# A change to a kernel

A Trainium2 kernel in Tile. Each change is traced through the code before it is run; then its result is given, and at the end why.

## The inputs

From the reference program:

~~~python
kernel_name = 'mk_gnn_preln_d1_gnn_r8_ca77dd'
_drawn_inputs = setup_inputs
def setup_inputs(seed: int=0):
    np.random.seed(seed)
    _w = jnp.asarray
    def _rec_inputs():
        import jax
        import jax.numpy as jnp
        _gk = jax.random.key(seed)
        x = -0.000202 + 1 * jax.random.normal(jax.random.fold_in(_gk, 1), (6250, 128), jnp.float32)
        src = jax.random.randint(jax.random.fold_in(_gk, 2), (200000,), 0, 6250, jnp.int32)
        dst = jnp.minimum((6250 * jax.random.uniform(jax.random.fold_in(_gk, 3), (200000,)) ** 2.0).astype(jnp.int32), 49999)
        _o = jnp.argsort(dst, stable=True)
        src = src[_o]
        dst = dst[_o]
        edge_attr_20 = jax.random.uniform(jax.random.fold_in(_gk, 11), (200000, 20), jnp.float32, 0.0, 1)
        edge_weight1 = jax.random.uniform(jax.random.fold_in(_gk, 13), (200000, 1), jnp.float32, 0.0, 1)
        return (x, src, dst, edge_attr_20, edge_weight1)
    x, src, dst, edge_attr_20, edge_weight1 = _rec_inputs()
    def _L0_gnn_setup():
        import jax, jax.numpy as jnp
        import numpy as np
        N_ATOMS = 6250
        N_PAIRS = 200000
        F = 128
        NF = 128
        RBF = 20
        LOG2 = float(np.log(2.0))
        def shifted_softplus(x):
            return jax.nn.softplus(x) - LOG2
        key = jax.random.key(seed)
        ks = jax.random.split(key, 12)
        inv = lambda n: 1.0 / np.sqrt(n)
        return {'atomic_embedding': jax.random.normal(ks[0], (N_ATOMS, F), jnp.float32), 'pair_indices': jax.random.randint(ks[1], (2, N_PAIRS), 0, N_ATOMS, jnp.int32), 'f_ij': jax.random.uniform(ks[2], (N_PAIRS, RBF), jnp.float32), 'f_ij_cutoff': jax.random.uniform(ks[3], (N_PAIRS, 1), jnp.float32), 'W_in': jax.random.normal(ks[4], (F, NF), jnp.float32) * inv(F), 'W_f1': jax.random.normal(ks[5], (RBF, NF), jnp.float32) * inv(RBF), 'b_f1': jnp.zeros((NF,), jnp.float32), 'W_f2': jax.random.normal(ks[6], (NF, NF), jnp.float32) * inv(NF), 'b_f2': jnp.zeros((NF,), jnp.float32), 'W_o1': jax.random.normal(ks[7], (NF, F), jnp.float32) * inv(NF), 'b_o1': jnp.zeros((F,), jnp.float32), 'W_o2': jax.random.normal(ks[8], (F, F), jnp.float32) * inv(F), 'b_o2': jnp.zeros((F,), jnp.float32)}
    _L0_gnn_all = _L0_gnn_setup()
    _L0_gnn_in = {k: v for k, v in _L0_gnn_all.items() if k in ('W_in', 'W_f1', 'b_f1', 'W_f2', 'b_f2', 'W_o1', 'b_o1', 'W_o2', 'b_o2')}
    del _L0_gnn_all
    return {'x': x, 'src': src, 'dst': dst, 'edge_attr_20': edge_attr_20, 'edge_weight1': edge_weight1, 'L0_gnn_W_in': _L0_gnn_in['W_in'], 'L0_gnn_W_f1': _L0_gnn_in['W_f1'], 'L0_gnn_b_f1': _L0_gnn_in['b_f1'], 'L0_gnn_W_f2': _L0_gnn_in['W_f2'], 'L0_gnn_b_f2': _L0_gnn_in['b_f2'], 'L0_gnn_W_o1': _L0_gnn_in['W_o1'], 'L0_gnn_b_o1': _L0_gnn_in['b_o1'], 'L0_gnn_W_o2': _L0_gnn_in['W_o2'], 'L0_gnn_b_o2': _L0_gnn_in['b_o2']}
def setup_inputs(seed=0):
    import zlib
    import numpy as np
    out = dict(_drawn_inputs(seed))
    spreads = {'L0_gnn_b_f1': (0.0, 0.1),
     'L0_gnn_b_f2': (0.0, 0.1),
     'L0_gnn_b_o1': (0.0, 0.1),
     'L0_gnn_b_o2': (0.0, 0.1)}
    factors = {}
    for name, (base, spread) in spreads.items():
        noise = np.random.default_rng([zlib.crc32(name.encode()), seed]).standard_normal(out[name].shape)
        drawn = base * np.exp(spread * noise) if base else spread * noise
        out[name] = jnp.asarray(drawn.astype(out[name].dtype))
    for name, factor in factors.items():
        out[name] = (out[name] * factor).astype(out[name].dtype)
    return out
~~~

## The kernel

This version passes the check below. Parts that the changes do not touch are left out, as marked.

~~~python
from contextlib import ExitStack
import concourse.bass as bass
import concourse.tile as tile
from concourse import mybir
from concourse._compat import with_exitstack
F32 = mybir.dt.float32
BF16 = mybir.dt.bfloat16
I32 = mybir.dt.int32
I16 = mybir.dt.int16
F16 = mybir.dt.float16
AF = mybir.ActivationFunctionType
ALU = mybir.AluOpType
AX = mybir.AxisListType
PSUM = bass.MemoryType.PSUM
DRAM = bass.MemoryType.DRAM
SP = mybir.EngineType.SP
EPS = 1e-5
P = 128
SC = 1024
SEG = 512
GRP = 16
CAP = 32
OVC = 64
SLOTS = GRP * CAP + OVC
# ... lines 25 to 33 stand in the diff
LCAP = 7
ZK = 120
GK = 126
PREP_GAP = 9
TAIL_AHEAD = 5
WIN = 21
# ... lines 40 to 46 left out
TREL, TC, TLOC, TGRP = 120, 121, 124, 125
ZMAX = 60.0
@with_exitstack
def tile_gnn(ctx: ExitStack, tc: tile.TileContext, x, fB, fG, cT, cG, srcT, srcr, dstr, dstG, win_, wf1, bf1c, wf2, bias,
# ... lines 51 to 53 left out
    NP = x.shape[0]
    NB, RB, BE = fB.shape
    EP = NB * BE
# ... lines 57 to 59 left out
    NSC = EP // SC
    HALF = NSC // 2
    spread = big(NSC)
    NCH = -(-n_edges // P)
    NQ = -(-NCH // 4)
    NPT = NP // P
    groups = node_groups(NP)
    tgroups = [(g * 512, min(4, (NP - g * 512) // P)) for g in range(-(-NP // 512))]
# ... lines 68 to 70 left out
    GN = NP // GRP
# ... lines 72 to 75 left out
    kinds = plan(NQ)
    NI = len(kinds)
    dq, d = {}, 0
# ... lines 79 to 81 left out
    splain = [q for q in range(NI) if kinds[q] == "S"]
    plain = {q: n for n, q in enumerate(splain)}
    mpq = [q for q in range(NI) if kinds[q] == "G"]
# ... lines 85 to 92 stand in the diff
    LB, LE = listed(NS) if spread else (0, 0)
    CE = min(128, EP // P) if spread else EP // P
    CB = min(4 * NS + 64, EP // P) if spread else 0
    lend = splain[LE - 1] if LE else 0
# ... lines 97 to 108 left out
    cp = ctx.enter_context(tc.tile_pool(name="cp", bufs=1))
    dp = ctx.enter_context(tc.tile_pool(name="dp", bufs=1, space=DRAM))
    edge = ctx.enter_context(ExitStack())
    ld = edge.enter_context(tc.tile_pool(name="ld", bufs=3))
    wk = edge.enter_context(tc.tile_pool(name="wk", bufs=2))
    sp_ = edge.enter_context(tc.tile_pool(name="sp", bufs=4))
    ps = edge.enter_context(tc.tile_pool(name="ps", bufs=2, space=PSUM))
    accs = []
    for k in range(NACC):
        a_ = dp.tile([ACC_R + LR, P], F32, name=f"acc{k}")
        accs.append(a_)
    tab = dp.tile([NP * 3, P], BF16, name="tab")
    reld = dp.tile([NSC, SC], BF16, name="reld")
# ... lines 122 to 127 stand in the diff
    fmax = cp.tile([P, NBS + 2 * len(rounds)], F32, name="fmax")
    zcol = cp.tile([P, 4], F32, name="zcol")
    loads = {}
# ... lines 131 to 137 stand in the diff
    bf = wk.tile([P, P], F32, tag="dg", name="bf", bufs=1)
    bo2b = cp.tile([P, P], F32, name="bo2b")
    bo1_sb = cp.tile([P, 1], F32, name="bo1_sb")
    nbo1 = cp.tile([P, 1], F32, name="nbo1")
    srcT_sb = cp.tile([P, EP // P], I16, name="srcT_sb")
# ... lines 143 to 147 left out
    iotw = cp.tile([P, GN // 2 + SLOTS], F16, name="iot")
    iot = iotw[:, GN // 2:]
# ... lines 150 to 167 stand in the diff
    wgt2 = con[:, 2:3]
    trash = con[:, 3:4]
# ... lines 170 to 172 left out
    rowg = con[:, 16:17]
# ... lines 174 to 182 left out
    def rows(t, o, T):
        n = min(T, 2)
        return t[o:o + T * P, :].rearrange("(h p t) f -> p h (t f)", p=P, t=n)
    def wide(t, T):
        return t.rearrange("p (h t) f -> p h (t f)", t=min(T, 2))
    def nodes(t, o, T):
# ... lines 189 to 204 stand in the diff
        nc.vector.tensor_scalar(var[:, :T], mv[:, :T, 1], EPS, None, op0=ALU.add)
        pst[g] = {"mv": mv, "var": var}
    def prep_rs0(g):
        T = groups[g][1]
# ... lines 209 to 212 left out
    def prep_norm(g):
        o, T = groups[g]
        rs = wk.tile([P, 4], F32, tag="rs", name="rs", bufs=1)
        r0 = pst[g]["r0"]
        nc.vector.tensor_tensor(rs[:, :T], r0[:, :T], r0[:, :T], op=ALU.mult)
        nc.vector.tensor_tensor(rs[:, :T], rs[:, :T], pst[g]["var"][:, :T], op=ALU.mult)
        nc.vector.tensor_scalar(rs[:, :T], rs[:, :T], -0.5, 1.5, op0=ALU.mult, op1=ALU.add)
# ... lines 220 to 226 stand in the diff
        T = groups[g][1]
        hps = ps.tile([P, 4, P], F32, tag="B", name="hps", bufs=4)
        for t in range(T):
            nc.tensor.transpose(hps[:, t, :], pst[g]["xn"][:, t, :], idt)
        pst[g]["hps"] = hps
    def prep_relu(g):
        T = groups[g][1]
# ... lines 234 to 237 left out
        T = groups[g][1]
        xps = ps.tile([P, 4, P], F32, tag="B", name="xps", bufs=4)
# ... lines 240 to 243 left out
        T = groups[g][1]
# ... lines 245 to 248 left out
        T = groups[g][1]
# ... lines 250 to 253 left out
        T = groups[g][1]
        nc.scalar.copy(pst[g]["x3"][:, :T, 1], pst[g]["rm"][:, :T])
    def prep_x3(g):
        o, T = groups[g]
# ... lines 258 to 262 left out
        o, T = groups[g]
# ... lines 264 to 267 left out
        t_ = ld.tile([P, FE], F32, tag="fb", name="fb", bufs=2)
# ... lines 269 to 287 left out
    def load_s(k):
        qs = splain[2 * k:2 * k + 2]
# ... lines 290 to 305 left out
    def windows(q):
        s, j = divmod(dq[q], 2)
        _, regs = nc.values_load_multi_w_load_instructions(
            base_i[s % HALF:s % HALF + 1, s // HALF, 2 * j:2 * j + 2], engines=[SP], min_val=0, max_val=caps[s],
# ... lines 310 to 316 stand in the diff
    def s1_pe(q):
        z = ps.tile([P, 512], F32, tag="A", name="z", bufs=4)
        if kinds[q] == "S":
# ... lines 320 to 322 left out
            nc.tensor.matmul(z, wsg[:ZK], mp[q]["tb"][:ZK], start=True, stop=True)
# ... lines 324 to 334 left out
    def s1_oh(q):
# ... lines 336 to 338 left out
        if j == 0:
            rb = loads[k][1]
            oh = wk.tile([P, 512], BF16, tag="oh", name="oh")
# ... lines 342 to 346 left out
    def sb_load(k):
        qs = splain[2 * k:2 * k + 2]
        t_ = ld.tile([P, 2 * SEG], I16, tag="sb", name="sb", bufs=3)
# ... lines 350 to 360 left out
    def s1_eq(q):
# ... lines 362 to 364 left out
        eq = wk.tile([P, 4, P], F32, tag="eq", name="eq", bufs=3)
# ... lines 366 to 372 left out
    def l_eq(k):
        n = 2 * k
        eq = wk.tile([P, 8, P], BF16, tag="eq", name="eql", bufs=3)
# ... lines 376 to 378 left out
    def l_count(g):
        t = ps.tile([P, 512], F32, tag="B", name="lcnt", bufs=4)
        for k in range(2):
            eq = lst.pop(("eq", 2 * g + k))
# ... lines 383 to 401 left out
        t = ps.tile([P, 512], F32, tag="B", name="lpre", bufs=4)
# ... lines 403 to 407 left out
        row = sp_.tile([P, 4 * SW], F32, tag="lrow", name="lrow", bufs=1)
        nc.vector.tensor_scalar(row, j, pre, None, op0=ALU.add)
        oh = sp_.tile([P, P + LCAP + 1], BF16, tag="loh", name="loh", bufs=1)
        nc.vector.tensor_scalar(oh[:, :P + LCAP], iotl, pre, None, op0=ALU.is_equal)
        bad = sp_.tile([P, 4 * SW], F32, tag="lbad", name="lbad", bufs=1)
        nc.vector.tensor_scalar(bad, row, float(P), None, op0=ALU.is_gt)
        nc.vector.scalar_tensor_tensor(bad, j, float(LCAP), bad, op0=ALU.is_gt, op1=ALU.max)
        nc.vector.tensor_scalar(row, row, float(l_base(w) - 1), None, op0=ALU.add)
        nc.vector.scalar_tensor_tensor(j, row, trash, bad, op0=ALU.subtract, op1=ALU.mult)
        nc.vector.tensor_tensor(row, row, j, op=ALU.subtract)
        nc.vector.tensor_tensor(row, row, dup, op=ALU.mult)
# ... lines 419 to 426 left out
        t = wk.tile([P, 4 * SW], BF16, tag="pr", name="lsel", bufs=1)
# ... lines 428 to 435 left out
        t = ps.tile([P, 512], F32, tag="B", name="lid", bufs=4)
        oh, two = lst.pop(("oh", w)), lst.pop(("two", w))
# ... lines 438 to 444 left out
        t_ = wk.tile([P, NACC, P], F32, tag="pt", name="lm")
# ... lines 446 to 452 left out
        dg = wk.tile([P, P], F32, tag="h", name="ldg", bufs=1)
# ... lines 454 to 456 left out
        eq = wk.tile([P, P], F32, tag="dg", name="leq", bufs=1)
        nc.vector.tensor_scalar(eq, mp["L", j].pop("row")[:, :P], idl[:, j:j + 1], None, op0=ALU.is_equal)
        mp["L", j]["eq"] = eq
    def l_sum(j):
        t = ps.tile([P, 512], F32, tag="B", name="lsum", bufs=4)
        for k in range(NACC):
            nc.tensor.matmul(t[:, :P], mp["L", j]["eq"], lst["m", j][:, k], start=(k == 0), stop=(k == NACC - 1))
        nc.tensor.matmul(t[:, P:P + 1], mp["L", j]["eq"], wgt, start=True, stop=True)
# ... lines 465 to 472 left out
        nc.vector.scalar_tensor_tensor(jd[:, 1:2], mp["L", j]["os"][:, P:P + 1], wgt2, jd[:, 0:1], op0=ALU.is_lt,
                                       op1=ALU.mult)
# ... lines 475 to 478 left out
        xg = ps.tile([P, 4, P], F32, tag="A", name="xg", bufs=4)
        W = ps.tile([P, 4, P], F32, tag="A", name="W", bufs=4)
# ... lines 481 to 487 left out
                nc.tensor.matmul(xg[:, c, :], st[q]["oh"][a:a + NR, c * P:(c + 1) * P], wn[a:a + NR, c // 2, :],
                                 start=True, stop=True)
# ... lines 490 to 494 left out
                    nc.tensor.matmul(xg[:, c, :], oh[:GK, c * P:(c + 1) * P], mp[q]["wg"][:GK], start=True, stop=True)
# ... lines 496 to 500 left out
                    nc.tensor.matmul(xg[h:h + OVC, k // 2, :], oh[:GK, k * OVC:(k + 1) * OVC], mp[g]["wg"][:GK],
                                     start=True, stop=True)
# ... lines 503 to 536 left out
            pp = ps.tile([P, 2, 256], F32, tag="B", name="pp", bufs=4)
# ... lines 538 to 540 left out
                    nc.tensor.matmul(pp[:, c, :129], st[q]["eq"][:, k, :], m[:, k, :129], start=True, stop=True)
            st[q]["p"].append(pp)
    def s3_copy(q, h):
        n = min(2, xchunks(q) - 2 * h)
        if h == 0:
            st[q]["s"] = sp_.tile([P, 4, 132], F32, tag="s", name="s")
# ... lines 547 to 582 left out
    def scatter(s, ji, rows=ACC_R):
        k = acc_of(sc_n[0])
        sc_n[0] += 1
        nc.gpsimd.indirect_dma_start(out=accs[k][:rows, :], out_offset=bass.IndirectOffsetOnAxis(ap=ji, axis=0), in_=s,
                                     in_offset=None, compute_op=ALU.add)
# ... lines 588 to 615 stand in the diff
        o = ps_t.rearrange("p (j c) -> p j c", c=4 * w)
# ... lines 617 to 619 left out
    def rank_count(r):
        n = rk[r]["n"]
        t = ps.tile([P, 512], F32, tag="B", name="rkp", bufs=4)
        before_me(t[:, :n * GRP], rk[r]["G"].rearrange("p x g -> p (x g)"), GRP)
# ... lines 624 to 635 stand in the diff
        t = ps.tile([P, 512], F32, tag="B", name="rko", bufs=4)
        before_me(t[:, :rk[r]["n"]], rk[r]["ov"], 1)
        rk[r]["po"] = t
    def rank_slot(r):
# ... lines 640 to 660 stand in the diff
                                    op0=ALU.is_equal)
        mp.setdefault(q, {})["pm"] = pm
# ... lines 663 to 708 stand in the diff
        return 4 * min(4, len(rounds[r]) - 4 * h)
    gf = {}
# ... lines 711 to 717 stand in the diff
        k = NBS + 2 * r + h
        nc.vector.tensor_reduce(fmax[:, k:k + 1], gf[r, h]["f"][:, :hn(r, h)], axis=AX.XY, op=ALU.max,
# ... lines 720 to 722 left out
        t_ = wk.tile([P, 16, P], BF16, tag="ged", name="ged")
# ... lines 724 to 735 left out
    def g_4(r, h):
        n = hn(r, h)
        t_ = gf[r, h]["ged"]
        nc.vector.tensor_tensor(t_[:, :n, 5 * RB:6 * RB], gf[r, h].pop("fr")[:, :n], t_[:, :n, 3 * RB:4 * RB],
# ... lines 740 to 748 stand in the diff
        ed = inputs_of(q)
        for c in range(4):
            nc.tensor.matmul(t, ed[:, c], mp[q]["pm"][:, c, :GRP * CAP], start=(c == 0), stop=(c == 3))
        mp[q]["q"] = t
    def perm_out(q):
        tb = wk.tile([P, 512], BF16, tag="tb", name="tb", bufs=2)
# ... lines 755 to 761 stand in the diff
            ed = inputs_of(p)
            for c in range(4):
                nc.tensor.matmul(t[:, h * OVC:(h + 1) * OVC], ed[:, c], mp[p]["pm"][:, c, GRP * CAP:], start=(c == 0),
# ... lines 765 to 784 stand in the diff
        mp[q]["col"] = t
        if q in xqi:
# ... lines 787 to 795 stand in the diff
        eng = nc.vector.tensor_copy if q in xqi else nc.scalar.copy
        eng(cg.rearrange("p c k -> p (c k)"), mp[q].pop("col")[:, :16])
        mp[q]["cg"] = cg
    def x_eq(q):
        n = xchunks(q)
        cg = mp[q]["cg"]
        eq = wk.tile([P, 4, P], F32, tag="eq", name="eq", bufs=3)
# ... lines 803 to 808 left out
        t = ps.tile([P, 512], F32, tag="B", name="orow", bufs=4)
        nc.tensor.matmul(t[:, :P], onesf, mp[q]["dg"], start=True, stop=True)
# ... lines 811 to 817 left out
    def part_1(q):
        pr = wk.tile([P, 4, 3, P], BF16, tag="mst", name="mst", bufs=PARTS)
        nc.scalar.copy(pr[:, :, 0], high(st[q]["m"]))
        mp[q]["ms"] = pr
    def part_r(q):
        r = wk.tile([P, 4, P], F32, tag="xc", name="pr", bufs=3)
        m = st[q]["m"]
        nc.vector.tensor_tensor(r, m, high(m), op=ALU.subtract)
        st[q]["r"] = r
# ... lines 827 to 838 stand in the diff
    def unit_pe(r, s):
        ts = []
# ... lines 841 to 847 stand in the diff
                    v = slice(g * CAP, (g + 1) * CAP)
                    nc.tensor.matmul(ts[g][:, :GN], mp[q]["ms"][v, s, k], mp[q]["oh"][v],
                                     start=(q == qs[0] and k == 0), stop=(q == qs[-1] and k == 2))
# ... lines 851 to 878 left out
        t_ = ld.tile([P, 4 * CQ], F32, tag="cb", name="cb", bufs=2)
# ... lines 880 to 882 left out
        t_ = wk.tile([P, b - a], I32, tag="mst", name="srci", bufs=PARTS)
# ... lines 884 to 891 left out
    with tc.manual_schedule():
# ... lines 893 to 927 left out
        for gx_ in gxs:
# ... lines 929 to 938 stand in the diff
            nc.vector.tensor_copy(p[:, 0], src)
            nc.vector.tensor_tensor(r, src, p[:, 0], op=ALU.subtract)
# ... lines 941 to 946 left out
        def rel(s, lo, hi, tag, **kw):
# ... lines 948 to 952 left out
            rel_f = wk.tile([HALF, hi - lo], F32, tag="ged" if s == 0 else "eq", name="rel_f", bufs=2 if s == 0 else 3)
# ... lines 954 to 994 left out
        for i in range(2):
            m_ = cp.tile([P, 4, 132], F32, name=f"m{i}")
# ... lines 997 to 1003 stand in the diff
        nc.vector.tensor_copy(seli, tsel.to_broadcast([P, P]))
        nc.vector.tensor_copy(selc[:, 2:3], tsel)
        nc.vector.tensor_copy(selc[:, 1:2], idt[:, TLOC:TLOC + 1])
# ... lines 1007 to 1017 left out
        def at(i, point, fn, *a):
            hooks.setdefault((i, point), []).append((fn, a))
        def run(i, point):
            for fn, a in hooks.pop((i, point), []):
                fn(*a)
# ... lines 1023 to 1080 left out
        mid = clear(NI // 2, busy) - 6 if spread else 0
# ... lines 1082 to 1086 left out
        def late_bias():
# ... lines 1088 to 1090 left out
            bps = ps.tile([P, 4, P], F32, tag="B", name="bps", bufs=4)
# ... lines 1092 to 1102 left out
            t_ = ps.tile([P, 512], F32, tag="B", name="gps", bufs=4)
# ... lines 1104 to 1112 left out
            t_ = ps.tile([P, 512], F32, tag="B", name="lps", bufs=4)
# ... lines 1114 to 1122 left out
        def r0_tp(g):
            T = tgroups[g][1]
            tp = ps.tile([P, 4, P], F32, tag="B", name="rtp", bufs=4)
            for t in range(T):
                nc.tensor.transpose(tp[:, t, :], pst["r", g][:, t, :], idt)
            pst["p", g] = tp
        def r0_add(g):
# ... lines 1130 to 1140 stand in the diff
            at(k, "PE2", bound_sum)
            at(k + 1, "D0", bound_max)
            k = clear(NI - 1, busy)
# ... lines 1144 to 1146 left out
        else:
            for fn in (bound_abs, bound_sum, bound_max):
                at(0, "D0", fn)
            for fn in (large_own, large_any, large_all):
                at(NI + 1, "D0", fn)
# ... lines 1152 to 1160 stand in the diff
            r0_at = i
            at(i - 2, "L", r0_load, g)
            at(i, "PE2", r0_tp, g)
            at(i + 1, "D0", r0_add, g)
# ... lines 1165 to 1185 stand in the diff
                at(t - 6, "D2", g_4, r, h)
                at(t - 5, "A1", g_5, r, h)
        for k in range(1, -(-NS // 2)):
# ... lines 1189 to 1223 left out
        if LE:
            for k in range(NACC):
                for j in range(ZL):
                    at((0, 3, 6, 9)[k] + j + 1, "L", zero_list, k, j)
        for q in mpq:
            at(q - 5, "L", load_g, q)
# ... lines 1230 to 1249 stand in the diff
            at(k, "PE2", s3_pe, q)
            at(k + 1, "A0", s3_copy, q, 0)
            at(k + 1, "A0", s3_copy, q, 1)
            at(k + 1, "DM", s3_idx, q)
# ... lines 1254 to 1272 stand in the diff
                s1_oh(i)
            run(i, "D1")
# ... lines 1275 to 1288 left out
            if 0 <= i - 4 < NI and plainq(i - 4):
                s3_ji(i - 4)
# ... lines 1291 to 1296 stand in the diff
            if 0 <= i - 3 < NI and plainq(i - 3):
                s3_idx(i - 3)
# ... lines 1299 to 1317 left out
    nc.vector.tensor_reduce(dmax, dropT, axis=AX.X, op=ALU.max)
# ... lines 1319 to 1321 left out
    fps = ps.tile([1, 8], F32, tag="A", name="fps", bufs=4)
# ... lines 1323 to 1332 left out
    with tc.For_i(0, redo, 1):
# ... lines 1334 to 1341 left out
        with tc.For_i(0, trips, 1) as ci:
# ... lines 1343 to 1365 left out
            ft = wk.tile([P, P], BF16, tag="oh", name="fft")
# ... lines 1367 to 1390 left out
            z = ps.tile([P, P], F32, tag="A", name="fz", bufs=4)
# ... lines 1392 to 1398 left out
            W = ps.tile([P, P], F32, tag="A", name="fW", bufs=4)
# ... lines 1400 to 1404 left out
            eq = wk.tile([P, P], F32, tag="eq", name="feq", bufs=3)
            nc.vector.tensor_tensor(eq, sb, scol.to_broadcast([P, P]), op=ALU.is_equal)
            pp = ps.tile([P, 132], F32, tag="B", name="fpp", bufs=4)
            nc.tensor.matmul(pp[:, :129], eq, m[:, :129], start=True, stop=True)
            s = wk.tile([P, P], F32, bufs=1, tag="dg", name="fs")
# ... lines 1410 to 1418 left out
    la = ctx.enter_context(tc.tile_pool(name="la", bufs=TAIL_AHEAD + 2))
    tk = ctx.enter_context(tc.tile_pool(name="tk", bufs=3))
    pt = ctx.enter_context(tc.tile_pool(name="pt", bufs=2, space=PSUM))
    with tc.manual_schedule():
        tl = {}
        TG = len(tgroups)
# ... lines 1425 to 1468 left out
        def t_y(g):
# ... lines 1470 to 1472 left out
            tl[g]["y"] = y
        def t_out(g):
# ... lines 1475 to 1481 stand in the diff
                n = min(T, 2)
                for h in range(T // n):
# ... lines 1484 to 1487 left out
                                          y[:full, h * n:(h + 1) * n])
                    if rest:
# ... lines 1490 to 1495 stand in the diff
        for j in range(-1, TG + 4):
            if TAIL_AHEAD <= j + TAIL_AHEAD < TG:
# ... lines 1498 to 1514 left out
def sorted_quads(nq):
    qs, q = [], MP0
    while q < nq - MPEND:
        qs.append(q)
        q += MPGAPS[(len(qs) - 1) % len(MPGAPS)]
# ... lines 1520 to 1534 stand in the diff
def listed(ns):
# ... lines 1536 to 1543 stand in the diff
    return i
def node_groups(n):
# ... lines 1546 to 1548 left out
    return n_sc >= 64
# ... lines 1550 to 1557 stand in the diff
def prep_end(g):
    busy = all_busy(8 * PREP_GAP * (g + 8))
    return clear(prep_start(g) + 2, busy) + 1
def base_caps(n, n_sc):
    groups = node_groups(n)
    kinds = plan(2 * n_sc)
    at, d, s = {}, 0, []
# ... lines 1565 to 1575 left out
    ends = [prep_end(g) for g in range(len(groups))] if big(n_sc) else []
# ... lines 1577 to 1594 left out
    be = 4 * SC
# ... lines 1596 to 1636 left out
    idt = np.eye(P).astype(np.float32)
# ... lines 1638 to 1660 left out
def kernel(**inputs):
# ... lines 1662 to 1667 left out
    for name, a in _layout(inputs).items():
        a = np.ascontiguousarray(a)
        arrays[f"in_{name}_dram"] = a
        args.append(nc.dram_tensor(f"in_{name}_dram", a.shape, mybir.dt.from_np(a.dtype), kind="ExternalInput").ap())
    args.append(nc.dram_tensor("out_0_dram", (n_nodes, P), F32, kind="ExternalOutput").ap())
# ... lines 1673 to 1676 left out
~~~

## The check

Each version is built for the chip and then run in the instruction-level simulator with its race detector on. The run must end, and the outputs must be finite and agree with the reference within bounds. A version can fail by a data race, a semaphore race, a deadlock, NaN or inf, wrong values, a read of memory that it has not written, or a refusal by the build. The simulator fills memory that was never written with NaN and refuses most reads of bytes that still belong to an earlier tile. Tile gives a tile its slot at its first write; tiles of one tag take their slots in the order in which the code first writes them, while other ready work may be reordered; a deadlock over slots is found when the kernel is built.

## Change 1, to the kernel above

~~~diff
--- before.py
+++ after.py
@@ -25,9 +25,11 @@
 MP0 = 8
 MPGAPS = (2, 2, 2, 2, 2, 2, 2, 3)
 MPEND = 1
-RND = 8
-PARTS = 11
-UNITS = (3, 7, 9, 11)
+BAT = 8
+RND = 12
+PARTS = 16
+BULK = 4
+MAGIC = 12582912.0
 SW = 16
 LEARLY = 8
 LLATE = 16
@@ -85,8 +87,10 @@
     mpi = {q: n for n, q in enumerate(mpq)}
     xqs = [q for q in range(NI) if kinds[q] == "X"]
     xqi = {q: n for n, q in enumerate(xqs)}
-    rounds = [mpq[r:r + RND] for r in range(0, len(mpq), RND)]
-    units = unit_its(rounds)
+    rounds = [mpq[r:r + BAT] for r in range(0, len(mpq), BAT)]
+    urounds = [mpq[r:r + RND] for r in range(0, len(mpq), RND)]
+    uslots = unit_slots(rounds, urounds)
+    units = {i for us in uslots for i in us}
     busy = grouped_its(rounds) | units
     NS = len(splain)
     NBS = -(-NS * SEG // BE)
@@ -122,6 +126,7 @@
     src16 = dp.tile([NSC, SC], I16, name="src16")
     fsd = dp.tile([NBS, 3, RB * BE], BF16, name="fsd")
     fone = dp.tile([3, RB, P], BF16, name="fone")
+    rowd = dp.tile([len(kinds), 512], BF16, name="rowd")
     base_d = dp.tile([NSC, SC // WSEG], I32, name="base_d")
     dropd = dp.tile([P, EP // P], BF16, name="dropd")
     con = cp.tile([P, 20], F32, name="con")
@@ -131,7 +136,6 @@
     st = {}
     fst = {}
     idt = cp.tile([P, P], F32, name="idt")
-    x_sb = cp.tile([P, NPT, P], F32, name="x_sb")
     win_sb = cp.tile([P, P], F32, name="win_sb")
     w1f = wk.tile([K1, P], F32, tag="a", name="w1f")
     w2 = cp.tile([P, P], F32, name="w2")
@@ -150,18 +154,15 @@
     tri = cp.tile([P, P], BF16, name="tri")
     onesb = cp.tile([P, P], BF16, name="onesb")
     onesf = cp.tile([P, P], F32, name="onesf")
-    thr = cp.tile([P, GRP - 1], F32, name="thr")
-    ge = cp.tile([P, 4 * RND, GRP + 1], BF16, name="ge")
     dropT = cp.tile([P, EP // P], BF16, name="dropT")
     bf1 = cp.tile([P, 1], F32, name="bf1")
-    selr = cp.tile([P, P], BF16, name="selr")
     seli = cp.tile([P, P], BF16, name="seli")
     selc = cp.tile([P, 4], BF16, name="selc")
     lowb = cp.tile([P, P], BF16, name="lowb")
     mx = cp.tile([P, 4, 132], F32, name="mx")
     gxs = []
     for i in range(2):
-        gx_ = cp.tile([P, 4 * RND, 8], BF16, name=f"gx{i}")
+        gx_ = cp.tile([P, 4 * BAT * BULK, 8], BF16, name=f"gx{i}")
         gxs.append(gx_)
     rowid = con[:, 0:1]
     wgt = con[:, 1:2]
@@ -189,16 +190,18 @@
         return t[:, o:o + T * P].rearrange("f (h p t) -> f h t p", p=P, t=min(T, 2))
     def tiles(t, T):
         return t[:, :T].rearrange("f (h t) p -> f h t p", t=min(T, 2))
+    pst = {}
     def xt_load(g):
         o, T = groups[g]
-        nc.sync.dma_start(wide(x_sb[:, o // P:o // P + T], T), rows(x, o, T))
-    pst = {}
+        t_ = ld.tile([P, 2, P], F32, tag="xt", name="xt", bufs=2)
+        nc.sync.dma_start(wide(t_[:, :T], T), rows(x, o, T))
+        pst["x", g] = t_
     def prep_stat(g):
         o, T = groups[g]
         bn = wk.tile([P, 4, 6], F32, tag="bn", name="bn", bufs=1)
         mv = wk.tile([P, 4, 2], F32, tag="mv", name="mv", bufs=1)
         for t in range(T):
-            nc.vector.bn_stats(bn[:, t], x_sb[:, o // P + t])
+            nc.vector.bn_stats(bn[:, t], pst["x", g][:, t])
         for t in range(T):
             nc.vector.bn_aggr(mv[:, t], bn[:, t])
         var = wk.tile([P, 4], F32, tag="var", name="var", bufs=1)
@@ -220,7 +223,7 @@
         nc.vector.tensor_tensor(rs[:, :T], rs[:, :T], r0[:, :T], op=ALU.mult)
         xn = wk.tile([P, 2, P], F32, tag="rm", name="xn", bufs=1)
         for t in range(T):
-            nc.vector.tensor_scalar(xn[:, t], x_sb[:, o // P + t], pst[g]["mv"][:, t, 0:1], rs[:, t:t + 1],
+            nc.vector.tensor_scalar(xn[:, t], pst["x", g][:, t], pst[g]["mv"][:, t, 0:1], rs[:, t:t + 1],
                                     op0=ALU.subtract, op1=ALU.mult)
         pst[g]["xn"] = xn
     def prep_tp(g):
@@ -310,7 +313,7 @@
             skip_runtime_bounds_check_because="clamped on the chip to [0, top]")
         return regs
     def load_g(q):
-        wg = ld.tile([P, P], BF16, tag="wg", name="wg", bufs=RND + 4)
+        wg = ld.tile([P, P], BF16, tag="wg", name="wg", bufs=BAT + 3)
         for c, r in enumerate(windows(q)):
             nc.sync.dma_start(wg[c * NR:(c + 1) * NR], tab[bass.ds(r * 3, NR), :])
         mp.setdefault(q, {})["wg"] = wg
@@ -588,28 +591,26 @@
     rk = {}
     mp = {}
     def rank_group(r):
-        qs = mpq[RND * r:RND * r + RND]
+        qs = mpq[BAT * r:BAT * r + BAT]
         nc4 = 4 * len(qs)
-        srcf = wk.tile([P, 4 * RND], F32, tag="srcf", name="srcf", bufs=1)
-        o = 4 * (NS + RND * r)
+        srcf = wk.tile([P, 4 * BAT], F32, tag="srcf", name="srcf", bufs=1)
+        o = 4 * (NS + BAT * r)
         nc.vector.tensor_copy(srcf[:, :nc4], srcT_sb[:, o:o + nc4])
         srcf = srcf[:, :nc4]
-        n = [P, nc4, GRP - 1]
-        nc.vector.tensor_tensor(ge[:, :nc4, 1:GRP], srcf.unsqueeze(2).to_broadcast(n),
-                                thr.unsqueeze(1).to_broadcast(n), op=ALU.is_ge)
-        G = wk.tile([P, 4 * RND, GRP], BF16, tag="G", name="G", bufs=1)
-        nc.vector.tensor_tensor(G[:, :nc4], ge[:, :nc4, :GRP], ge[:, :nc4, 1:], op=ALU.subtract)
-        rk[r] = {"G": G[:, :nc4], "n": nc4, "qs": qs, "srcf": srcf}
+        cnt = wk.tile([P, 4 * BAT], F32, tag="cnt", name="cnt", bufs=1)[:, :nc4]
+        nc.vector.tensor_scalar(cnt, srcf, 1.0 / GN, 0.5 / GN - 0.5, op0=ALU.mult, op1=ALU.add)
+        nc.vector.tensor_scalar(cnt, cnt, MAGIC, MAGIC, op0=ALU.add, op1=ALU.subtract)
+        n = [P, nc4, GRP]
+        G = wk.tile([P, 4 * BAT, GRP], BF16, tag="G", name="G", bufs=1)
+        nc.vector.tensor_tensor(G[:, :nc4], iot[:, :GRP].unsqueeze(1).to_broadcast(n),
+                                cnt.unsqueeze(2).to_broadcast(n), op=ALU.is_equal)
+        rk[r] = {"G": G[:, :nc4], "n": nc4, "qs": qs, "srcf": srcf, "cnt": cnt}
     def rank_local(r):
-        nc4, srcf = rk[r]["n"], rk[r]["srcf"]
-        cnt = wk.tile([P, 4 * RND], F32, tag="cnt", name="cnt", bufs=1)
-        nc.vector.tensor_reduce(cnt[:, :nc4], ge[:, :nc4, 1:GRP], axis=AX.X, op=ALU.add)
-        loc = wk.tile([P, 4 * RND], F32, tag="loc", name="loc", bufs=1)
-        nc.vector.scalar_tensor_tensor(loc[:, :nc4], cnt[:, :nc4], float(-GN), srcf, op0=ALU.mult, op1=ALU.add)
-        gx = gxs[r % 2]
-        nc.vector.tensor_scalar(gx[:, :nc4, TLOC - ZK], loc[:, :nc4], float(-(GN // 2)), None, op0=ALU.add)
-        nc.vector.tensor_copy(gx[:, :nc4, TGRP - ZK], cnt[:, :nc4])
-        rk[r]["cnt"] = cnt[:, :nc4]
+        nc4 = rk[r]["n"]
+        gx = gx_of(r)
+        nc.vector.scalar_tensor_tensor(gx[:, :, TLOC - ZK], rk[r]["cnt"], float(-GN), rk[r]["srcf"], op0=ALU.mult,
+                                       op1=ALU.add)
+        nc.scalar.copy(gx[:, :, TGRP - ZK], rk[r]["cnt"])
     def before_me(ps_t, src, w):
         n = src.shape[1]
         nc.tensor.matmul(ps_t, tri, src, start=True, stop=False)
@@ -624,12 +625,12 @@
         rk[r]["ps"] = t
     def rank_own(r):
         n = rk[r]["n"]
-        pr = wk.tile([P, 4 * RND, GRP], F32, tag="eq", name="pr", bufs=3)[:, :n]
+        pr = wk.tile([P, 4 * BAT, GRP], F32, tag="eq", name="pr", bufs=3)[:, :n]
         nc.vector.tensor_tensor(pr, rk[r]["ps"][:, :n * GRP].rearrange("p (x g) -> p x g", g=GRP), rk[r]["G"],
                                 op=ALU.mult)
-        rank = wk.tile([P, 4 * RND], F32, tag="rank", name="rank", bufs=1)[:, :n]
+        rank = wk.tile([P, 4 * BAT], F32, tag="rank", name="rank", bufs=1)[:, :n]
         nc.vector.tensor_reduce(rank, pr, axis=AX.X, op=ALU.add)
-        ov = wk.tile([P, 4 * RND], BF16, tag="ov", name="ov", bufs=1)[:, :n]
+        ov = wk.tile([P, 4 * BAT], BF16, tag="ov", name="ov", bufs=1)[:, :n]
         nc.vector.tensor_scalar(ov, rank, float(CAP), None, op0=ALU.is_ge)
         rk[r]["rank"], rk[r]["ov"] = rank, ov
     def rank_over(r):
@@ -640,21 +641,21 @@
         n = rk[r]["n"]
         po = rk[r]["po"][:, :n]
         ov = rk[r]["ov"]
-        a = wk.tile([P, 4 * RND], F32, tag="ra", name="ra", bufs=1)[:, :n]
+        a = wk.tile([P, 4 * BAT], F32, tag="ra", name="ra", bufs=1)[:, :n]
         nc.vector.scalar_tensor_tensor(a, rk[r]["cnt"], float(CAP), rk[r]["rank"], op0=ALU.mult, op1=ALU.add)
-        t = wk.tile([P, 4 * RND], F32, tag="rt", name="rt", bufs=1)
+        t = wk.tile([P, 4 * BAT], F32, tag="rt", name="rt", bufs=1)
         tn = t[:, :n]
         nc.vector.scalar_tensor_tensor(tn, po, float(GRP * CAP), a, op0=ALU.add, op1=ALU.subtract)
         nc.vector.tensor_tensor(tn, tn, ov, op=ALU.mult)
         nc.vector.tensor_tensor(a, a, tn, op=ALU.add)
         nc.vector.scalar_tensor_tensor(tn, po, float(OVC), ov, op0=ALU.is_ge, op1=ALU.mult)
-        pos = wk.tile([P, 4 * RND], F32, tag="pos", name="pos")
+        pos = wk.tile([P, 4 * BAT], F32, tag="pos", name="pos")
         nc.vector.scalar_tensor_tensor(pos[:, :n], tn, 4096.0, a, op0=ALU.mult, op1=ALU.add)
-        o = 4 * (NS + RND * r)
+        o = 4 * (NS + BAT * r)
         nc.vector.tensor_copy(dropT[:, o:o + n], tn)
         rk[r] = {"pos": pos}
     def perm_oh(q):
-        r, j = divmod(mpi[q], RND)
+        r, j = divmod(mpi[q], BAT)
         pm = wk.tile([P, 4, SLOTS], BF16, tag="pm", name="pm")
         for c in range(4):
             nc.vector.tensor_scalar(pm[:, c], iot[:, :SLOTS], rk[r]["pos"][:, 4 * j + c:4 * j + c + 1], None,
@@ -663,46 +664,50 @@
     def high(t):
         return t.bitcast(BF16)[:, :, 1::2]
     gi = {}
-    def g_index(r):
-        n = len(rounds[r])
-        d = dq[rounds[r][0]]
-        dg = ld.tile([P, 4 * RND], I32, tag="gd", name="gd", bufs=2)
-        nc.sync.dma_start(dg[:, :4 * n], dstG[:, 4 * RND * r:4 * RND * r + 4 * n])
-        cg = ld.tile([P, 4 * RND], F32, tag="gc", name="gc", bufs=2)
-        nc.sync.dma_start(cg[:, :4 * n], cG[:, 4 * RND * r:4 * RND * r + 4 * n])
-        bx = ld.tile([P, 4 * RND], I32, tag="gb", name="gb", bufs=2)
-        m = 4 * n - 2
-        nc.sync.dma_start(bx[:, :m], base_d.rearrange("s k -> (s k)")[2 * d:2 * d + m].unsqueeze(0)
-                          .to_broadcast([P, m]))
-        gi[r] = dg, cg, bx
-    def g_rel(r):
-        n = len(rounds[r])
-        dg, _, bx = gi[r]
-        rl = wk.tile([P, 4 * RND], F32, tag="ra", name="grel", bufs=1)[:, :4 * n]
-        fa = wk.tile([P, 4 * RND], F32, tag="rt", name="gfar", bufs=1)[:, :4 * n]
-        four = lambda t: t.rearrange("p (j w c) -> p j w c", w=2, c=2)
+    def gx_of(r):
+        o = 4 * BAT * (r % BULK)
+        return gxs[r // BULK % 2][:, o:o + 4 * len(rounds[r])]
+    def g_index(b):
+        rs = range(b * BULK, min((b + 1) * BULK, len(rounds)))
+        n = sum(len(rounds[r]) for r in rs)
+        o = 4 * BAT * BULK * b
+        dg = ld.tile([P, 4 * BAT * BULK], I32, tag="gd", name="gd", bufs=1)
+        nc.sync.dma_start(dg[:, :4 * n], dstG[:, o:o + 4 * n])
+        cg = ld.tile([P, 4 * BAT * BULK], F32, tag="gc", name="gc", bufs=1)
+        nc.sync.dma_start(cg[:, :4 * n], cG[:, o:o + 4 * n])
+        bx = ld.tile([P, 4 * BAT * BULK], I32, tag="gb", name="gb", bufs=1)
+        for r in rs:
+            d = dq[rounds[r][0]]
+            m = 4 * len(rounds[r]) - 2
+            k = 4 * BAT * (r % BULK)
+            nc.sync.dma_start(bx[:, k:k + m], base_d.rearrange("s k -> (s k)")[2 * d:2 * d + m].unsqueeze(0)
+                              .to_broadcast([P, m]))
+        gi[b] = dg, cg, bx, n
+    def four(t, n):
+        return t[:, :4 * n].rearrange("p (j w c) -> p j w c", w=2, c=2)
+    def g_rel(b):
+        dg, _, bx, n = gi[b]
+        rl = wk.tile([P, 4 * BAT * BULK], F32, tag="grel", name="grel", bufs=1)
+        fa = wk.tile([P, 4 * BAT * BULK], F32, tag="gfar", name="gfar", bufs=1)
         for w in range(2):
-            b = bx.rearrange("p (j x) -> p j x", x=4)[:, :n, w]
-            nc.vector.tensor_tensor(four(rl)[:, :, w], four(dg[:, :4 * n])[:, :, w],
-                                    b.unsqueeze(2).to_broadcast([P, n, 2]), op=ALU.subtract)
-        nc.vector.tensor_scalar(fa, rl, 0.0, None, op0=ALU.is_lt)
-        nc.vector.scalar_tensor_tensor(fa, rl, float(WIN), fa, op0=ALU.is_ge, op1=ALU.add)
-        nc.vector.scalar_tensor_tensor(rl, fa, 16384.0, rl, op0=ALU.mult, op1=ALU.add)
-        gx = four_gx(r)
+            v = bx.rearrange("p (j x) -> p j x", x=4)[:, :n, w]
+            nc.vector.tensor_tensor(four(rl, n)[:, :, w], four(dg, n)[:, :, w], v.unsqueeze(2).to_broadcast([P, n, 2]),
+                                    op=ALU.subtract)
+        rn, fn = rl[:, :4 * n], fa[:, :4 * n]
+        nc.vector.tensor_scalar(fn, rn, 0.0, None, op0=ALU.is_lt)
+        nc.vector.scalar_tensor_tensor(fn, rn, float(WIN), fn, op0=ALU.is_ge, op1=ALU.add)
+        nc.vector.scalar_tensor_tensor(rn, fn, 16384.0, rn, op0=ALU.mult, op1=ALU.add)
+        gx = gxs[b % 2][:, :4 * n, 0].rearrange("p (j w c) -> p j w c", w=2, c=2)
         for w in range(2):
-            nc.vector.tensor_scalar(gx[:, :, w], four(rl)[:, :, w], float(1 + WIN * w), None, op0=ALU.add)
-    def four_gx(r):
-        n = len(rounds[r])
-        return gxs[r % 2][:, :4 * n, 0].rearrange("p (j w c) -> p j w c", w=2, c=2)
-    def g_cut(r):
-        n = 4 * len(rounds[r])
-        _, cg, _ = gi.pop(r)
-        gx = gxs[r % 2]
+            nc.vector.tensor_scalar(gx[:, :, w], four(rl, n)[:, :, w], float(1 + WIN * w), None, op0=ALU.add)
+    def g_cut(b):
+        _, cg, _, n = gi.pop(b)
+        gx, cg = gxs[b % 2][:, :4 * n], cg[:, :4 * n]
         k = TC - ZK
-        nc.vector.tensor_copy(gx[:, :n, k], cg[:, :n])
-        nc.vector.tensor_tensor(cg[:, :n], cg[:, :n], gx[:, :n, k], op=ALU.subtract)
-        nc.vector.tensor_copy(gx[:, :n, k + 1], cg[:, :n])
-        nc.vector.tensor_tensor(gx[:, :n, k + 2], cg[:, :n], gx[:, :n, k + 1], op=ALU.subtract)
+        nc.vector.tensor_copy(gx[:, :, k], cg)
+        nc.vector.tensor_tensor(cg, cg, gx[:, :, k], op=ALU.subtract)
+        nc.vector.tensor_copy(gx[:, :, k + 1], cg)
+        nc.vector.tensor_tensor(gx[:, :, k + 2], cg, gx[:, :, k + 1], op=ALU.subtract)
     def halves(r):
         return [h for h in range(2) if len(rounds[r]) > 4 * h]
     def hn(r, h):
@@ -711,7 +716,7 @@
     def g_load(r, h):
         n = hn(r, h)
         t_ = ld.tile([P, 16, RB], F32, tag="fe", name="fe", bufs=2)
-        o = 4 * RND * r + 16 * h
+        o = 4 * BAT * r + 16 * h
         nc.sync.dma_start(t_[:, :n], fG[:, o * RB:(o + n) * RB].rearrange("p (k r) -> p k r", r=RB))
         gf[r, h] = {"f": t_}
     def g_max(r, h):
@@ -740,9 +745,9 @@
                                 op=ALU.subtract)
     def g_5(r, h):
         n = hn(r, h)
-        nc.scalar.copy(gf[r, h]["ged"][:, :n, ZK:], gxs[r % 2][:, 16 * h:16 * h + n])
+        nc.scalar.copy(gf[r, h]["ged"][:, :n, ZK:], gx_of(r)[:, 16 * h:16 * h + n])
     def inputs_of(q):
-        r, j = divmod(mpi[q], RND)
+        r, j = divmod(mpi[q], BAT)
         return gf[r, j // 4]["ged"][:, 4 * (j % 4):4 * (j % 4) + 4]
     def permute(q):
         t = ps.tile([P, 512], F32, tag="B", name="pq", bufs=4)
@@ -755,7 +760,7 @@
         nc.scalar.copy(tb, mp[q].pop("q"))
         mp[q]["tb"] = tb
     def over_pe(q):
-        r, j = divmod(mpi[q], RND)
+        r, j = divmod(mpi[q], BAT)
         qs = rounds[r][j // 2 * 2:j + 1]
         t = ps.tile([P, 512], F32, tag="B", name="po", bufs=4)
         for h, p in enumerate(qs):
@@ -765,20 +770,17 @@
                                  stop=(c == 3))
         mp[q]["po"] = t
     def over_out(q):
-        r, j = divmod(mpi[q], RND)
+        r, j = divmod(mpi[q], BAT)
         w = (j % 2 + 1) * OVC
         if j < 2:
             tx_ = wk.tile([P, 512], BF16, tag="tx", name="tx")
             mp[xqs[r]] = {"tb": tx_}
-            if len(rounds[r]) < RND:
+            if len(rounds[r]) < BAT:
                 nc.vector.memset(tx_, 0.0)
         o = j // 2 * 2 * OVC
         nc.scalar.copy(mp[xqs[r]]["tb"][:, o:o + w], mp[q].pop("po")[:, :w])
     def places_pe(q):
         tb = mp[q]["tb"]
-        t = ps.tile([P, 512], F32, tag="B", name="rel", bufs=4)
-        nc.tensor.matmul(t[:GK], selr[:, :GK], tb, start=True, stop=True)
-        mp[q]["rel"] = t
         t = ps.tile([P, 512], F32, tag="B", name="col", bufs=4)
         for c in range(4):
             nc.tensor.matmul(t[:, 4 * c:4 * c + 4], tb[:, c * P:(c + 1) * P], selc, start=True, stop=True)
@@ -787,9 +789,14 @@
             t = ps.tile([P, 512], F32, tag="B", name="ids", bufs=4)
             nc.tensor.matmul(t, seli, tb, start=True, stop=True)
             mp[q]["ids"] = t
+    def places_row(q):
+        nc.sync.dma_start(rowd[q:q + 1, :], mp[q]["tb"][TREL:TREL + 1, :])
+        t_ = ld.tile([P, 512], BF16, tag="rg", name="rg", bufs=2)
+        nc.sync.dma_start(t_[:GK], rowd[q:q + 1, :].to_broadcast([GK, 512]))
+        mp[q]["row"] = t_
     def places_oh(q):
         oh = wk.tile([P, 512], BF16, tag="ohg", name="ohg")
-        nc.vector.tensor_scalar(oh[:GK], mp[q].pop("rel")[:GK], rowg[:GK], None, op0=ALU.is_equal)
+        nc.vector.tensor_scalar(oh[:GK], mp[q].pop("row")[:GK], rowg[:GK], None, op0=ALU.is_equal)
         mp[q]["ohg"] = oh
     def places_out(q):
         cg = sp_.tile([P, 4, 4], F32, tag="cg", name="cg", bufs=PARTS + 5)
@@ -827,12 +834,12 @@
     def part_2(q):
         nc.scalar.copy(mp[q]["ms"][:, :, 1], high(st[q]["r"]))
     def part_3(q):
-        r = st.pop(q)["r"]
+        r = st[q]["r"]
         nc.vector.tensor_tensor(mp[q]["ms"][:, :, 2], r, high(r), op=ALU.subtract)
     def unit_oh(r, s, h):
-        qs = rounds[r]
+        qs = urounds[r]
         for q in qs[:len(qs) // 2] if h == 0 else qs[len(qs) // 2:]:
-            so = wk.tile([P, GN], BF16, tag="so", name="so", bufs=RND + 2)
+            so = wk.tile([P, GN], BF16, tag="so", name="so", bufs=RND + 1)
             nc.vector.tensor_scalar(so, iotw[:, :GN], mp[q]["cg"][:, s, 1:2], None, op0=ALU.is_equal)
             mp[q]["oh"] = so
     un = {}
@@ -841,7 +848,7 @@
         for g in range(4):
             t = ps.tile([P, 512], F32, tag="B", name="un", bufs=4)
             ts.append(t)
-        qs = rounds[r]
+        qs = urounds[r]
         for q in qs:
             for k in range(3):
                 for g in range(4):
@@ -929,10 +936,7 @@
             nc.vector.memset(gx_, 0.0)
         nc.vector.memset(dropT, 0.0)
         nc.vector.tensor_copy(wgtb, wgt)
-        nc.vector.memset(ge[:, :, 0:1], 1.0)
-        nc.vector.memset(ge[:, :, GRP:], 0.0)
         nc.vector.tensor_scalar(tri, iot[:, :P], lane, None, op0=ALU.is_gt)
-        nc.vector.tensor_scalar(thr, iot[:, 1:GRP], float(GN), None, op0=ALU.mult)
         def split3(dst, src, rows, c0, tag):
             p = wk.tile([rows, 3, P], BF16, tag="e", name=f"{tag}_parts")
             r = wk.tile([rows, P], F32, tag="xc", name=f"{tag}_rem", bufs=3)
@@ -997,7 +1001,6 @@
             nc.vector.tensor_copy(m_[:, :, 128:129], wgt.unsqueeze(1).to_broadcast([P, 4, 1]))
             ms.append(m_)
         nc.vector.tensor_copy(mx[:, :, 128:129], wgt.unsqueeze(1).to_broadcast([P, 4, 1]))
-        nc.vector.tensor_copy(selr, idt[:, TREL:TREL + 1].to_broadcast([P, P]))
         tsel = sp_.tile([P, 1], F32, tag="ltot", name="tsel", bufs=1)
         nc.vector.scalar_tensor_tensor(tsel, idt[:, TGRP:TGRP + 1], float(GN), idt[:, TLOC:TLOC + 1], op0=ALU.mult,
                                        op1=ALU.add)
@@ -1130,11 +1133,6 @@
             o, T = tgroups[g]
             v = nodes(accT, o, T)
             nc.vector.tensor_tensor(v, tiles(pst["p", g], T), v, op=ALU.add)
-        def x_bias(t):
-            n = min(4, NPT - t)
-            v = x_sb[:, t:t + n]
-            nc.vector.tensor_tensor(v, v, bo2b.unsqueeze(1).to_broadcast([P, n, P]),
-                                    op=ALU.add)
         if spread:
             k = clear(mid + 9, busy)
             at(k - 1, "D2", bound_abs)
@@ -1152,9 +1150,6 @@
         at(mid, "L", late_loads)
         at(mid + 6 if spread else 0, "PE2", late_bias)
         at(mid + 7 if spread else 0, "D0", late_add)
-        for t in range(0, NPT, 4):
-            i = mid + 8 * (t // 4) if spread else 0
-            at(min(i + 9, NI + 1), "D2", x_bias, t)
         r0_at = 0
         for g in range(len(tgroups)):
             i = clear(max(r0_at + 1, ret_at + 5), busy)
@@ -1165,21 +1160,20 @@
         for r, qs in enumerate(rounds):
             p = qs[0]
             early = p < 11
-            at(max(0, p - 18), "L", g_index, r)
-            at(0 if early else p - 11, "D2", rank_group, r)
-            at(0 if early else p - 10, "D2", rank_local, r)
-            at(1 if early else clear(p - 9, units), "PE2", rank_count, r)
-            at(2 if early else clear(p - 9, units) + 1, "D0", rank_own, r)
-            k = 2 if early else clear(p - 7, units)
-            at(k, "PE2", rank_over, r)
-            at(k + 1, "D0", rank_slot, r)
-            assert k + 1 <= p - 5
-            at(1 if early else p - 12, "D2", g_rel, r)
-            at(1 if early else p - 12, "D2", g_cut, r)
+            at(0 if early else p - 12, "D2", rank_group, r)
+            at(0 if early else p - 12, "D2", rank_local, r)
+            at(1 if early else p - 9, "PE2", rank_count, r)
+            at(2 if early else p - 8, "D0", rank_own, r)
+            at(2 if early else p - 7, "PE2", rank_over, r)
+            at(3 if early else p - 6, "D0", rank_slot, r)
+            if r % BULK == 0:
+                at(max(0, p - 20), "L", g_index, r // BULK)
+                at(1 if early else p - 16, "D2", g_rel, r // BULK)
+                at(1 if early else p - 14, "D2", g_cut, r // BULK)
             for h in halves(r):
                 t = p + 8 * h
                 at(max(0, t - 16), "L", g_load, r, h)
-                at(0 if t < 9 else t - 9, "D2", g_max, r, h)
+                at(0 if t < 9 else t - 8, "D2", g_max, r, h)
                 at(0 if t < 9 else t - 9, "A1", g_1, r, h)
                 at(1 if t < 9 else t - 8, "D2", g_2, r, h)
                 at(2 if t < 9 else t - 7, "A1", g_3, r, h)
@@ -1230,20 +1224,22 @@
             at(q - 5, "D2", perm_oh, q)
             at(q - 4, "PE2", permute, q)
             at(q - 3, "A0", perm_out, q)
-            r, j = divmod(mpi[q], RND)
+            r, j = divmod(mpi[q], BAT)
             if j % 2 or q == mpq[-1]:
                 at(q - 4, "PE2", over_pe, q)
                 at(q - 3, "A0", over_out, q)
             at(q - 2, "PE1", places_pe, q)
-            at(q - 1, "D0", places_oh, q)
+            at(q - 2, "L", places_row, q)
             at(q - 1, "A0", places_out, q)
+            at(q, "D0", places_oh, q)
             at(q + 1, "DR", part_r, q)
-            at(q + 1, "A2", part_1, q)
+            at(q + 2, "A0", part_1, q)
             at(q + 2, "DR", part_3, q)
-            at(q + 2, "A0", part_2, q)
+            at(q + 2, "A1b", part_2, q)
         for q in xqs:
             at(q - 2, "PE1", places_pe, q)
-            at(q - 1, "D0", places_oh, q)
+            at(q - 2, "L", places_row, q)
+            at(q, "D0", places_oh, q)
             at(q - 1, "D0", places_out, q)
             at(q, "D0", x_eq, q)
             k = clear(q + 3, busy)
@@ -1254,19 +1250,19 @@
             at(k + 2, "A0", s3_ji, q)
             at(k + 2, "S", s3_scatter, q)
         last = mpq[-1]
-        for r in range(len(rounds)):
-            for s, k in enumerate(unit_slots(rounds, r)):
-                at(k - 1, "D2", unit_oh, r, s, 0)
+        for r, us in enumerate(uslots):
+            for s, k in enumerate(us):
+                at(k - 2, "D2", unit_oh, r, s, 0)
                 at(k - 1, "D2", unit_oh, r, s, 1)
                 at(k, "PE2", unit_pe, r, s)
                 at(k + 1, "D1", unit_evac, r, s)
         banked = {prep_tp: 1, prep_mm: 1, rank_count: 1, rank_over: 1, permute: 1, over_pe: 1, over_row: 1,
-                  late_bias: 1, r0_tp: 1, l_count: 1, l_sum: 1, l_before: 1, l_place: 1, unit_pe: 4, places_pe: 2,
+                  late_bias: 1, r0_tp: 1, l_count: 1, l_sum: 1, l_before: 1, l_place: 1, unit_pe: 4, places_pe: 1,
                   s3_pe: 2}
         full = {-1: False}
         r0_end = r0_at
         s1_pe(0)
-        for i in range(max(NI + 12, last + 16, r0_end + 2, lend + 30)):
+        for i in range(max(NI + 12, last + 18, r0_end + 2, lend + 30)):
             run(i, "L")
             run(i, "D0")
             if i < NI:
@@ -1291,6 +1287,7 @@
             run(i, "A1")
             if 0 <= i - 1 < NI:
                 s2_copy(i - 1)
+            run(i, "A1b")
             run(i, "DM")
             if 0 <= i - 1 < NI:
                 s2_m(i - 1)
@@ -1475,7 +1472,7 @@
             o, T = tgroups[g]
             w = T * P
             y = tk.tile([P, 4, P], F32, tag="yo", name="yo")
-            nc.vector.tensor_tensor(y[:, :T], tl[g]["y"][:, :T], x_sb[:, o // P:o // P + T, :], op=ALU.add)
+            nc.vector.tensor_tensor(y[:, :T], tl[g]["y"][:, :T], tl["x", g][:, :T], op=ALU.add)
             if N - o >= w:
                 nc.sync.dma_start(rows(out, o, T), wide(y[:, :T], T))
             else:
@@ -1490,6 +1487,12 @@
                         nc.sync.dma_start(out[b + full * n:b + full * n + rest, :].rearrange("(p t) f -> p t f", p=1),
                                           y[full:full + 1, h * n:h * n + rest])
             del tl[g]
+        for g in range(TG):
+            o, T = tgroups[g]
+            x_ = la.tile([P, 4, P], F32, tag="x", name="tx_in", bufs=TG)
+            nc.scalar.dma_start(wide(x_[:, :T], T), rows(x, o, T))
+            nc.gpsimd.tensor_tensor(x_[:, :T], x_[:, :T], bo2b.unsqueeze(1).to_broadcast([P, T, P]), op=ALU.add)
+            tl["x", g] = x_
         for g in range(min(TAIL_AHEAD, TG)):
             for k in (1, 2, 3):
                 t_load(g, k)
@@ -1520,15 +1523,26 @@
     return qs
 def plan(nq):
     gs = sorted_quads(nq)
-    ends = {q + 1 for q in gs[RND - 1::RND]} | ({gs[-1] + 1} if gs else set())
+    ends = {q + 1 for q in gs[BAT - 1::BAT]} | ({gs[-1] + 1} if gs else set())
     out = []
     for q in range(nq):
         out.append("G" if q in gs else "S")
         if q in ends:
             out.append("X")
     return out
-def unit_slots(rounds, r):
-    return [rounds[r][-1] + k for k in UNITS]
+def unit_slots(rounds, urounds):
+    taken = {qs[0] + k for qs in rounds for k in (-9, -7)}
+    out = []
+    for qs in urounds:
+        i, us = qs[-1] + 3, []
+        for k in range(4):
+            while i in taken:
+                i += 2
+            us.append(i)
+            taken.add(i)
+            i += (4, 2, 4, 0)[k] if qs is not urounds[-1] else 2
+        out.append(us)
+    return out
 def grouped_its(rounds):
     its = {q + k for qs in rounds for q in qs for k in (-4, -2)}
     return its | {qs[-1] for qs in rounds}
@@ -1536,8 +1550,6 @@
     k = (ns - LEARLY - LLATE) // SW
     b = (ns - LLATE - SW * k) // 4 * 4
     return b, b + SW * k
-def unit_its(rounds):
-    return {i for r in range(len(rounds)) for i in unit_slots(rounds, r)}
 def clear(i, busy, n=1):
     while any(i + k in busy for k in range(n)):
         i += 1
@@ -1550,8 +1562,9 @@
 def all_busy(nq):
     kinds = plan(nq)
     gs = [q for q, k in enumerate(kinds) if k == "G"]
-    rounds = [gs[r:r + RND] for r in range(0, len(gs), RND)]
-    return grouped_its(rounds) | unit_its(rounds)
+    rounds = [gs[r:r + BAT] for r in range(0, len(gs), BAT)]
+    urounds = [gs[r:r + RND] for r in range(0, len(gs), RND)]
+    return grouped_its(rounds) | {i for us in unit_slots(rounds, urounds) for i in us}
 def prep_start(g):
     busy = all_busy(8 * PREP_GAP * (g + 8))
     return clear(7 + PREP_GAP * (g - 1), busy) - 1
~~~

### Trace

1. Hunks in order.
 - Constants: `BAT = 8`, `RND = 12`, `PARTS = 16`, `BULK = 4`, `MAGIC`; `UNITS` goes.
 - `rounds` are cut by BAT, `urounds` by RND; `uslots` holds the unit iterations.
 - New DRAM `rowd`. `x_sb`, `thr`, `ge` and `selr` are removed. `gx` tiles widen to 4*BAT*BULK columns.
 - `xt_load` gets tag "xt", 2 slots. `prep_stat` and `prep_norm` read it. `wg` goes from 12 to 11 slots.
 - `rank_group` finds the group by rounding. `rank_local` writes TLOC and TGRP directly into gx.
 - `g_index`, `g_rel`, `g_cut` work per 4 batches, with tags "gd", "gc", "gb", "grel", "gfar".
 - `places_pe` loses the `rel` matmul; `places_row` writes a row to DRAM and loads it broadcast.
 - `part_3` stops popping `st`. `unit_oh` and `unit_pe` use `urounds`; "so" has 13 slots.
 - Scheduling: part_1 moves to q+2 "A0", part_2 to "A1b", unit_oh half 0 to k-2; `banked` and loop length change.
 - Tail: x is reloaded to `la` tag "x" and gets the bias on GpSimd.
 - `unit_slots` and `all_busy` are rewritten.

2. Is the rounded group right? NP is 6272 (49 tiles), so GN = 392. For src = 392g + l the first op gives g + (l+0.5)/392 - 0.5, strictly between g-0.5 and g+0.5. The nearest distance to a tie is 0.5/392 = 0.0013, far above fp32 error near 16. Adding 12582912 rounds to an integer, subtracting returns g. `op1=ALU.subtract` has the same constant. The Trainium skill's VectorE page gives fp32 internal compute, so this closes. G compares `iot[:, :GRP]` with g; `perm_oh` uses the same iot as slot numbers from 0, so iot[i] = i and the one-hot is right.

3. TLOC. The old code wrote `loc + float(-(GN // 2))`, that is -196..195. The new one writes `cnt * float(-GN) + srcf`, which is 0..391. Does a reader change to match? `unit_oh` still compares `iotw[:, :GN]` with `cg[:, s, 1:2]`, and `selc[:, 1:2]` is still the TLOC selector. Since `iot = iotw[:, GN // 2:]` starts at 0, a continuous iotw starts at -196. Its fill is left out, but the old values in -196..195 had to match it. Could srcT carry the shift on the host? The old `thr` was k*392 against the same raw `srcf`, so no. Local 10 now matches column 206 instead of 10, and local 300 matches none of -196..195. Also, gx is BF16, which cannot hold odd integers above 256. This gives wrong values, provided the kernel gets as far as running.

4. Positions of grouped quads. Start MP0 = 8, seven gaps of 2, then 3. `plan` puts X after the S at q+1 following each eighth. In NI numbering the first batch is 8,10,...,22, X is 24, the second batch is 26,...,40, X is 42, the third is 44,...,58, and the fourth starts at 62.

5. `unit_slots`, first uround: the twelve quads are 8..22 and 26,28,30,32, so qs[-1] = 32. `taken` holds p-9 and p-7 for each batch start: for p = 44 that is 35 and 37; for p = 62, 53 and 55. i = 35 is taken, 37 is taken, so the first slot is 39. Then +4 = 43, +2 = 45, +4 = 49. Slots are 39, 43, 45, 49.

6. Do 16 "mst" slots cover this? `part_1` allocates one per grouped quad at q+2 "A0". `unit_pe` reads `mp[q]["ms"][v, s, k]` for every s, so quad 8's tile is last read at s = 3, iteration 49. Allocations in order: 8..22 are eight and 26..40 are eight, sixteen tiles in all. The seventeenth is quad 44, written at iteration 46, "A0". It takes the slot of quad 8, whose last reader comes at iteration 49, "PE2".

7. Can ScalarE just wait there? `nc.scalar.copy(pr[:, :, 0], high(st[q]["m"]))` sits on the ScalarE stream at iteration 46, under `tc.manual_schedule()`. The PE page's matmuls complete in program order and the ScalarE queue is strict FIFO. Before its unit_pe at 49, TensorE must issue the main work of iterations 46 to 48. That work uses z and W from tag "A" with 4 slots, and the activations and copies (`s2_copy`, `perm_out`, `places_out`) that ScalarE issues after the blocked copy. For instance quad 48's `permute` result is copied by `perm_out` at 45, but quad 50's `tb` is produced at 47 and read by `places_pe` at 48. That read precedes unit_pe at 49 on TensorE. So ScalarE waits for PE(49), PE(48) waits for ScalarE(47): a cycle.

8. Check of the count against the passing code: slots L+3,7,9,11 with L = 22. Round tiles are 8; next quads 26, 28, 30 write at 27, 29, 31, making 11 = PARTS. Quad 32 writes at 33 "A2", in the same iteration as the last unit at 33 "PE2". That fits exactly, with no iteration to spare. The new count lacks that match: even the 17th tile is three iterations early. The second uround ends a batch and its last slot is likewise pushed past p-9 and p-7, to L+17.

9. Other places. `wg` with 11: batch 8..22 is read by X at 24, which runs its gather about one iteration on; by then loads for 26, 28, 30 (q-5) are out, making 11, so it holds. `places_row`: the DRAM write and the read are both on `rowd`, which Tile tracks; `tb` row 120 is written at q-3, one iteration earlier. `g_rel` leaves columns 2 and 3 of the last quad's bx unread, since only w = 0,1 are taken at stride 4. The gx parity tile is reused after 8 batches, read by g_5 before then. The GpSimd bias add uses SBUF operands only, so the bar on PSUM does not touch it. Removing `x_sb` frees 25088 bytes per partition, while wider rings add 5 "mst" slots of 3072 bytes and smaller items; no total can be formed.

10. Weighing: the "mst" slot cycle is fixed by printed slot numbers and is found when the kernel is built, before any value exists. The lost -196 shift would produce wrong values only in a kernel that runs. The forecast is a deadlock first, with wrong values as the runner-up.

Verdict before the run: it deadlocks (chance of passing: 6 in 100).

### Result

The version deadlocked.

~~~text
DeadlockException: Deadlock detected!
Tile mst_4348 (needed by I-4349, InstTensorCopy from kernel.py::827) is waiting for a slot of tag 'mst' (without tag= or offset=, a tile's tag is its name) of pool 'wk' (bufs=16); all of that tag's slots are held by mst_1195, mst_1372, mst_1516, mst_1688, mst_1878, mst_2027, mst_2195, mst_2320, mst_2620, mst_2797, mst_2900, mst_3054, mst_3183, mst_3355, mst_3615, mst_3760.
Tile xg_4398 (needed by I-4401, InstMatmult from kernel.py::498) is waiting for a slot of tag 'A' of pool 'ps' (bufs=4); all of that tag's slots are held by W_4333, W_4399, xg_4332, z_4343.
If the tiles on a line above must be live at the same time, raise bufs= for their tag or give some of them another tag.
  line 1686, in kernel: with tile.TileContext(nc) as tc:
~~~

## Why change 1 failed

Another version passed the same check. Against the failing version:

~~~diff
--- before.py
+++ after.py
@@ -595,10 +595,10 @@
         nc4 = 4 * len(qs)
         srcf = wk.tile([P, 4 * BAT], F32, tag="srcf", name="srcf", bufs=1)
         o = 4 * (NS + BAT * r)
-        nc.vector.tensor_copy(srcf[:, :nc4], srcT_sb[:, o:o + nc4])
+        nc.vector.tensor_scalar(srcf[:, :nc4], srcT_sb[:, o:o + nc4], float(GN // 2), None, op0=ALU.subtract)
         srcf = srcf[:, :nc4]
         cnt = wk.tile([P, 4 * BAT], F32, tag="cnt", name="cnt", bufs=1)[:, :nc4]
-        nc.vector.tensor_scalar(cnt, srcf, 1.0 / GN, 0.5 / GN - 0.5, op0=ALU.mult, op1=ALU.add)
+        nc.vector.tensor_scalar(cnt, srcf, 1.0 / GN, 0.5 / GN, op0=ALU.mult, op1=ALU.add)
         nc.vector.tensor_scalar(cnt, cnt, MAGIC, MAGIC, op0=ALU.add, op1=ALU.subtract)
         n = [P, nc4, GRP]
         G = wk.tile([P, 4 * BAT, GRP], BF16, tag="G", name="G", bufs=1)
@@ -1162,8 +1162,8 @@
             early = p < 11
             at(0 if early else p - 12, "D2", rank_group, r)
             at(0 if early else p - 12, "D2", rank_local, r)
-            at(1 if early else p - 9, "PE2", rank_count, r)
-            at(2 if early else p - 8, "D0", rank_own, r)
+            at(1 if early else p - 11, "PE2", rank_count, r)
+            at(2 if early else p - 10, "D0", rank_own, r)
             at(2 if early else p - 7, "PE2", rank_over, r)
             at(3 if early else p - 6, "D0", rank_slot, r)
             if r % BULK == 0:
@@ -1531,7 +1531,7 @@
             out.append("X")
     return out
 def unit_slots(rounds, urounds):
-    taken = {qs[0] + k for qs in rounds for k in (-9, -7)}
+    taken = {qs[0] + k for qs in rounds for k in (-11, -7)}
     out = []
     for qs in urounds:
         i, us = qs[-1] + 3, []
~~~

`part_1` takes one "mst" tile per grouped quad at q+2. `unit_pe` reads `mp[q]["ms"][v, s, k]` in all four units, so a tile stays held until its round's last unit. The first round of 12 is quads 8 to 22 and 26 to 32. `unit_slots` starts at 32+3 = 35. `taken` holds 44-9 = 35 and 44-7 = 37, so the units fall at 39, 43, 45 and 49. Quads 8 to 22 and 26 to 40 fill the 16 slots. Quad 44 asks for a seventeenth at iteration 46, but quad 8's tile is last read at 49. ScalarE stops at that copy, and its later evacuations do not run. TensorE therefore cannot get a slot of tag "A" for `xg` and never reaches the unit at 49. The message shows the 16 held "mst" tiles and the four held "A" tiles. The rule that decides is the code's `bufs=PARTS` together with the message.

The repair moves `rank_count` to p-11 and `taken` to (-11, -7), that is 33 and 37. The units become 35, 39, 41 and 45, so the last read comes before 46. This cures the cycle.

On a chip. The build stops while the instructions are being ordered, so no program exists and nothing reaches a chip.

The trace in hindsight. Steps 5 to 7 decided it: units at 39, 43, 45 and 49, sixteen tiles held, and the seventeenth request at 46. The message confirms both the tag and the count. Step 7 closed the cycle through `perm_out` and `places_pe`, while the message shows it through tag "A"; both hang on the same blocked copy. Step 3, the lost shift of 196, rested on the left-out fill of `iotw`. No run of the failing version reached values, so its effect is not run. The passing version does not have it: it subtracts `float(GN // 2)` in `rank_group` and drops the -0.5, which supports the step. Step 9 formed no space total; the build did not complain of space before the deadlock.

To carry over. When tiles held for a whole round get a longer round and the schedule of their last readers is recomputed, list the real iterations after every collision skip. Then check that the request numbered bufs+1 comes after the oldest tile's last read.
